# Moving the high/low split of the feature tile into the next tile's transpose phase, and redistributing the table lookups between tile and layer phases

A Trainium2 kernel in raw Bass, reviewed for correctness before it was run.

## The reference

~~~python
import numpy as np
import jax
import jax.numpy as jnp
def _softmax(x, axis=-1):
    return jax.nn.softmax(x, axis=axis)
def _gelu(x):
    return jax.nn.gelu(x, approximate=True)
def _silu(x):
    return jax.nn.silu(x)
def _sigmoid(x):
    return jax.nn.sigmoid(x)
def _layernorm(x, axis=-1, eps=1e-05):
    m = jnp.mean(x, axis=axis, keepdims=True)
    v = jnp.var(x, axis=axis, keepdims=True)
    return (x - m) / jnp.sqrt(v + eps)
def _scatter_add(tgt, idx, src, axis=0):
    return tgt.at[idx].add(src)
def _segment_sum(src, seg, n):
    return jax.ops.segment_sum(src, seg, n)
kernel_name = 'mk_dlrm_tower_d1_rec_r8_80108f'
def setup_inputs(seed: int=0):
    np.random.seed(seed)
    _w = jnp.asarray
    def _rec_inputs():
        import jax
        import jax.numpy as jnp
        _tk = jax.random.key(seed)
        ids = jnp.stack([jax.random.randint(jax.random.fold_in(_tk, 200 + f), (2048,), 0, v, jnp.int32) for f, v in enumerate([1250, 125000, 1000, 1000, 12500, 1000, 12500, 1000, 1250, 1000, 1250, 1250, 1250, 1000, 1250, 1250, 1250, 1000, 1000, 1000, 12500, 1000, 1000, 1250, 1250, 12500])], axis=1)
        tbl_0 = 0.05 * jax.random.normal(jax.random.fold_in(_tk, 500 + 0), (1250, 128), jnp.float32)
        tbl_1 = 0.05 * jax.random.normal(jax.random.fold_in(_tk, 500 + 1), (125000, 128), jnp.float32)
        tbl_2 = 0.05 * jax.random.normal(jax.random.fold_in(_tk, 500 + 2), (1000, 128), jnp.float32)
        tbl_3 = 0.05 * jax.random.normal(jax.random.fold_in(_tk, 500 + 3), (1000, 128), jnp.float32)
        tbl_4 = 0.05 * jax.random.normal(jax.random.fold_in(_tk, 500 + 4), (12500, 128), jnp.float32)
        tbl_5 = 0.05 * jax.random.normal(jax.random.fold_in(_tk, 500 + 5), (1000, 128), jnp.float32)
        tbl_6 = 0.05 * jax.random.normal(jax.random.fold_in(_tk, 500 + 6), (12500, 128), jnp.float32)
        tbl_7 = 0.05 * jax.random.normal(jax.random.fold_in(_tk, 500 + 7), (1000, 128), jnp.float32)
        tbl_8 = 0.05 * jax.random.normal(jax.random.fold_in(_tk, 500 + 8), (1250, 128), jnp.float32)
        tbl_9 = 0.05 * jax.random.normal(jax.random.fold_in(_tk, 500 + 9), (1000, 128), jnp.float32)
        tbl_10 = 0.05 * jax.random.normal(jax.random.fold_in(_tk, 500 + 10), (1250, 128), jnp.float32)
        tbl_11 = 0.05 * jax.random.normal(jax.random.fold_in(_tk, 500 + 11), (1250, 128), jnp.float32)
        tbl_12 = 0.05 * jax.random.normal(jax.random.fold_in(_tk, 500 + 12), (1250, 128), jnp.float32)
        tbl_13 = 0.05 * jax.random.normal(jax.random.fold_in(_tk, 500 + 13), (1000, 128), jnp.float32)
        tbl_14 = 0.05 * jax.random.normal(jax.random.fold_in(_tk, 500 + 14), (1250, 128), jnp.float32)
        tbl_15 = 0.05 * jax.random.normal(jax.random.fold_in(_tk, 500 + 15), (1250, 128), jnp.float32)
        tbl_16 = 0.05 * jax.random.normal(jax.random.fold_in(_tk, 500 + 16), (1250, 128), jnp.float32)
        tbl_17 = 0.05 * jax.random.normal(jax.random.fold_in(_tk, 500 + 17), (1000, 128), jnp.float32)
        tbl_18 = 0.05 * jax.random.normal(jax.random.fold_in(_tk, 500 + 18), (1000, 128), jnp.float32)
        tbl_19 = 0.05 * jax.random.normal(jax.random.fold_in(_tk, 500 + 19), (1000, 128), jnp.float32)
        tbl_20 = 0.05 * jax.random.normal(jax.random.fold_in(_tk, 500 + 20), (12500, 128), jnp.float32)
        tbl_21 = 0.05 * jax.random.normal(jax.random.fold_in(_tk, 500 + 21), (1000, 128), jnp.float32)
        tbl_22 = 0.05 * jax.random.normal(jax.random.fold_in(_tk, 500 + 22), (1000, 128), jnp.float32)
        tbl_23 = 0.05 * jax.random.normal(jax.random.fold_in(_tk, 500 + 23), (1250, 128), jnp.float32)
        tbl_24 = 0.05 * jax.random.normal(jax.random.fold_in(_tk, 500 + 24), (1250, 128), jnp.float32)
        tbl_25 = 0.05 * jax.random.normal(jax.random.fold_in(_tk, 500 + 25), (12500, 128), jnp.float32)
        _rk = jax.random.fold_in(_tk, 7)
        r_dense_features = -0.000520686 + 1.00062 * jax.random.normal(jax.random.fold_in(_rk, 101), (2048, 128), jnp.float32)
        W_top1 = 0.0405887 * jax.random.normal(jax.random.fold_in(_tk, 801), (607, 512), jnp.float32)
        W_top2 = 0.0441942 * jax.random.normal(jax.random.fold_in(_tk, 802), (512, 256), jnp.float32)
        W_top3 = 0.0625 * jax.random.normal(jax.random.fold_in(_tk, 803), (256, 1), jnp.float32)
        b_top1 = jnp.zeros((512,), jnp.float32)
        b_top2 = jnp.zeros((256,), jnp.float32)
        return (r_dense_features, ids, tbl_0, tbl_1, tbl_2, tbl_3, tbl_4, tbl_5, tbl_6, tbl_7, tbl_8, tbl_9, tbl_10, tbl_11, tbl_12, tbl_13, tbl_14, tbl_15, tbl_16, tbl_17, tbl_18, tbl_19, tbl_20, tbl_21, tbl_22, tbl_23, tbl_24, tbl_25, W_top1, b_top1, W_top2, b_top2, W_top3)
    r_dense_features, ids, tbl_0, tbl_1, tbl_2, tbl_3, tbl_4, tbl_5, tbl_6, tbl_7, tbl_8, tbl_9, tbl_10, tbl_11, tbl_12, tbl_13, tbl_14, tbl_15, tbl_16, tbl_17, tbl_18, tbl_19, tbl_20, tbl_21, tbl_22, tbl_23, tbl_24, tbl_25, W_top1, b_top1, W_top2, b_top2, W_top3 = _rec_inputs()
    def _L0_rec_setup():
        import jax, jax.numpy as jnp
        import numpy as np
        B, F, D = (2048, 26, 128)
        key = jax.random.key(seed)
        k1, k2 = jax.random.split(key)
        dense_features = jax.random.normal(k1, (B, D), dtype=jnp.float32)
        sparse_values = jax.random.normal(k2, (B, F, D), dtype=jnp.float32)
        return {'dense_features': dense_features, 'sparse_values': sparse_values}
    _L0_rec_all = _L0_rec_setup()
    _L0_rec_in = {k: v for k, v in _L0_rec_all.items() if k in ()}
    del _L0_rec_all
    return {'r_dense_features': r_dense_features, 'ids': ids, 'tbl_0': tbl_0, 'tbl_1': tbl_1, 'tbl_2': tbl_2, 'tbl_3': tbl_3, 'tbl_4': tbl_4, 'tbl_5': tbl_5, 'tbl_6': tbl_6, 'tbl_7': tbl_7, 'tbl_8': tbl_8, 'tbl_9': tbl_9, 'tbl_10': tbl_10, 'tbl_11': tbl_11, 'tbl_12': tbl_12, 'tbl_13': tbl_13, 'tbl_14': tbl_14, 'tbl_15': tbl_15, 'tbl_16': tbl_16, 'tbl_17': tbl_17, 'tbl_18': tbl_18, 'tbl_19': tbl_19, 'tbl_20': tbl_20, 'tbl_21': tbl_21, 'tbl_22': tbl_22, 'tbl_23': tbl_23, 'tbl_24': tbl_24, 'tbl_25': tbl_25, 'W_top1': W_top1, 'b_top1': b_top1, 'W_top2': W_top2, 'b_top2': b_top2, 'W_top3': W_top3}
def reference(r_dense_features, ids, tbl_0, tbl_1, tbl_2, tbl_3, tbl_4, tbl_5, tbl_6, tbl_7, tbl_8, tbl_9, tbl_10, tbl_11, tbl_12, tbl_13, tbl_14, tbl_15, tbl_16, tbl_17, tbl_18, tbl_19, tbl_20, tbl_21, tbl_22, tbl_23, tbl_24, tbl_25, W_top1, b_top1, W_top2, b_top2, W_top3):
    import jax
    import jax.numpy as jnp
    def _L0_rec_ref(dense_features, sparse_values):
        import jax, jax.numpy as jnp
        import numpy as np
        B, F, D = (2048, 26, 128)
        sd = jnp.einsum('bfd,bd->bf', sparse_values, dense_features)
        ss = jnp.einsum('bfd,bgd->bfg', sparse_values, sparse_values)
        iu, ju = jnp.triu_indices(F, k=1)
        pairs = ss[:, iu, ju]
        return jnp.concatenate([dense_features, sd, pairs], axis=1)
    e = jnp.stack([tbl_0[ids[:, 0]], tbl_1[ids[:, 1]], tbl_2[ids[:, 2]], tbl_3[ids[:, 3]], tbl_4[ids[:, 4]], tbl_5[ids[:, 5]], tbl_6[ids[:, 6]], tbl_7[ids[:, 7]], tbl_8[ids[:, 8]], tbl_9[ids[:, 9]], tbl_10[ids[:, 10]], tbl_11[ids[:, 11]], tbl_12[ids[:, 12]], tbl_13[ids[:, 13]], tbl_14[ids[:, 14]], tbl_15[ids[:, 15]], tbl_16[ids[:, 16]], tbl_17[ids[:, 17]], tbl_18[ids[:, 18]], tbl_19[ids[:, 19]], tbl_20[ids[:, 20]], tbl_21[ids[:, 21]], tbl_22[ids[:, 22]], tbl_23[ids[:, 23]], tbl_24[ids[:, 24]], tbl_25[ids[:, 25]]], axis=1)
    z = _L0_rec_ref(r_dense_features, e)
    z = z.reshape(z.shape[0], -1)
    h = jnp.concatenate([z, r_dense_features], axis=1)
    h = jnp.maximum(h @ W_top1 + b_top1, 0.0)
    h = jnp.maximum(h @ W_top2 + b_top2, 0.0)
    y = h @ W_top3
    return y
_drawn_inputs = setup_inputs
def setup_inputs(seed=0):
    import zlib
    import numpy as np
    out = dict(_drawn_inputs(seed))
    spreads = {'b_top1': (0.0, 0.1), 'b_top2': (0.0, 0.1)}
    factors = {}
    for name, (base, spread) in spreads.items():
        noise = np.random.default_rng([zlib.crc32(name.encode()), seed]).standard_normal(out[name].shape)
        drawn = base * np.exp(spread * noise) if base else spread * noise
        out[name] = jnp.asarray(drawn.astype(out[name].dtype))
    for name, factor in factors.items():
        out[name] = (out[name] * factor).astype(out[name].dtype)
    return out
~~~

## The kernel before

This version passed the check below.

~~~python
from contextlib import ExitStack
import concourse.bass as bass
from concourse import mybir
P = 128
Q = 32
F32 = mybir.dt.float32
F32R = mybir.dt.float32r
I32 = mybir.dt.int32
ACT = mybir.ActivationFunctionType
ALU = mybir.AluOpType
PICKED = (2, 3, 17, 18, 19, 21)
def runs(fields):
    out = []
    for at, f in enumerate(fields):
        if out and out[-1][1] + out[-1][2] == f:
            out[-1][2] += 1
        else:
            out.append([at, f, 1])
    return out
def part(n, places, i):
    return range(n * i // places, n * (i + 1) // places)
def dlrm_tower(nc, dense, ids, ids_t, tables, w_top1, b_top1, w_top2, b_top2, w_top3, out):
    B, D = dense.shape
    F = len(tables)
    NF = F + 1
    H1, H2 = w_top1.shape[1], w_top2.shape[1]
    U = 4
    BS = U * P
    BLOCKS = B // BS
    NG = 4
    NCOL = 28
    CH = NCOL // 4
    UG = 8
    UNITS = P // (NG * UG)
    N1, N2 = H1 // P, H2 // P
    turned = [f for f in range(NF) if f not in PICKED]
    TG = 4
    TGROUPS = -(-len(turned) // TG)
    NT = TGROUPS * U // 2
    NP = len(PICKED)
    V = tables[PICKED[0]].shape[0]
    VC = 8
    VP = V // VC
    RING = 4
    LOOKS = NP * VC
    TILE_LOOKS = LOOKS // 2 // U
    TILE_PLACES = 2 + UNITS
    LAYER_LOOKS = LOOKS - U * TILE_LOOKS
    L1_PLACES = 3
    LAYER_PLACES = 1 + N1 * L1_PLACES + 1 + N1 + 1
    assert all(tables[f].shape[0] == V for f in PICKED) and V == VC * VP and VP <= P and VC % RING == 0
    assert D == P and F < NCOL <= Q and B == BLOCKS * BS and TGROUPS * U % 2 == 0 and BLOCKS > 1
    with ExitStack() as ctx:
        def sb(name, shape, dt=F32):
            return ctx.enter_context(nc.sbuf_tensor(name, shape, dt))
        def psum(name, shape):
            return ctx.enter_context(nc.psum_tensor(name, shape, F32))
        def sem(name):
            return ctx.enter_context(nc.semaphore(name))
        ident = sb("ident", [P, P])
        ids_sb = sb("ids_sb", [P, B // P, F], I32)
        ids_now = sb("ids_now", [P, U, F], I32)
        rows = sb("rows", [P, U, len(turned), D])
        xt = sb("xt", [P, P, Q])
        looked = sb("looked", [P, 2, NP, BS])
        raw = sb("raw", [VP, 2, VC, D])
        tbl_hi = sb("tbl_hi", [VP, 2, VC, D], F32R)
        tbl_lo = sb("tbl_lo", [VP, 2, VC, D], F32R)
        ids_row = sb("ids_row", [P, 2, BS], I32)
        onehot = sb("onehot", [VP, RING, BS], F32R)
        row_no = sb("row_no", [P, VC])
        feat = sb("feat", [P, CH, P])
        feat_hi = sb("feat_hi", [P, CH, BS], F32R)
        feat_lo = sb("feat_lo", [P, CH, BS], F32R)
        x_hi = sb("x_hi", [P, BS], F32R)
        x_lo = sb("x_lo", [P, BS], F32R)
        w1_hi = sb("w1_hi", [P, CH, H1], F32R)
        w1_lo = sb("w1_lo", [P, CH, H1], F32R)
        w1x_hi = sb("w1x_hi", [P, H1], F32R)
        w1x_lo = sb("w1x_lo", [P, H1], F32R)
        w2 = sb("w2", [P, N1, H2])
        w3 = sb("w3", [P, N2])
        b1 = sb("b1", [P, N1])
        b2 = sb("b2", [P, N2])
        h1 = sb("h1", [P, N1, BS])
        h2 = sb("h2", [P, N2, BS])
        y = sb("y", [1, BS])
        late = U - 2
        assert 2 * len(turned) * D >= (CH + 2) * H1
        w1_raw = rows[:, late:U].rearrange("p u f d -> p (u f d)")[:, 0:(CH + 2) * H1]\
            .rearrange("p (c n) -> p c n", n=H1)
        ps_t = [psum(f"ps_t{i}", [P, TG * P]) for i in range(2)]
        ps_g = [psum(f"ps_g{i}", [P, UG, P]) for i in range(2)]
        ps_m, ps_l = psum("ps_m", [P, BS]), psum("ps_l", [P, BS])
        ident_zero, ident_ready = sem("ident_zero"), sem("ident_ready")
        row_no_ready = sem("row_no_ready")
        pads_ready = sem("pads_ready")
        w1_zero, w1_loaded, wx_loaded = sem("w1_zero"), sem("w1_loaded"), sem("wx_loaded")
        wx_summed, w1_hi_ready, w1_lo_ready = sem("wx_summed"), sem("w1_hi_ready"), sem("w1_lo_ready")
        wr_loaded = sem("wr_loaded")
        ids_loaded, ids_copied = sem("ids_loaded"), sem("ids_copied")
        tiles_begun = sem("tiles_begun")
        dense_loaded = [sem(f"dense_loaded{u}") for u in range(U)]
        gathered = [sem(f"gathered{u}") for u in range(U)]
        slot_free = sem("slot_free")
        raw_loaded = [sem(f"raw_loaded{i}") for i in range(2)]
        hi_ready, lo_ready = sem("hi_ready"), sem("lo_ready")
        onehot_ready = sem("onehot_ready")
        onehot_begun = sem("onehot_begun")
        l_ready, l_free = sem("l_ready"), sem("l_free")
        m_ready, m_free = sem("m_ready"), sem("m_free")
        filled = sem("filled")
        t_ready = [sem(f"t_ready{i}") for i in range(2)]
        t_free = [sem(f"t_free{i}") for i in range(2)]
        g_ready = sem("g_ready")
        g_free = [sem(f"g_free{i}") for i in range(2)]
        f_hi_ready, f_lo_ready = sem("f_hi_ready"), sem("f_lo_ready")
        y_stored = sem("y_stored")
        block = ctx.enter_context(nc.Block())
        def pair_row(a, b):
            return D + F + a * (F - 1) - a * (a - 1) // 2 + b - a - 1
        def before(k):
            return 2 if k >= 2 else k + NP - max(x for x in range(NP) if x % 2 == k % 2)
        def turns_done(i, s, u):
            return NT * s + len(range(i, TGROUPS * (u + 1), 2)) + 1
        def tile_looks(u, i):
            return [u * TILE_LOOKS + x for x in part(TILE_LOOKS, TILE_PLACES, i)]
        def layer_looks(i):
            return [U * TILE_LOOKS + x for x in part(LAYER_LOOKS, LAYER_PLACES, i)]
        @block.gpsimd
        def _(pool):
            pool.wait_ge(ident_zero, 1)
            nc.gpsimd.affine_select(out=ident[:, :], in_=ident[:, :], compare_op=ALU.not_equal, fill=1.0,
                                    base=0, pattern=[[-1, P]], channel_multiplier=1).then_inc(ident_ready, 1)
            nc.gpsimd.iota(row_no[:, :], pattern=[[1, VC]], base=0, channel_multiplier=VC,
                           allow_small_or_imprecise_dtypes=True).then_inc(row_no_ready, 1)
            pool.wait_ge(ids_loaded, 16)
            with pool.Fori(0, BLOCKS) as s:
                for u in range(U):
                    pool.wait_ge(slot_free, U * s + u + 1)
                    nc.gpsimd.tensor_copy(ids_now[:, u, :], ids_sb[:, U * s + u, :]).then_inc(ids_copied, 1)
                    pool.wait_ge(ids_copied, U * s + u + 1)
                    pool.sem_inc(tiles_begun, 1)
                    for at, f in enumerate(turned[:-1]):
                        pool.indirect_dma_start(
                            rows[:, u, at, :], None, tables[f],
                            bass.IndirectOffsetOnAxis(ids_now[:, u, f:f + 1], 0)).then_inc(gathered[u], 16)
        @block.sync
        def _(sp):
            def load_lookup(blk, k, first=False):
                b, f = k % 2, PICKED[k]
                if not (first and k < 2):
                    sp.wait_ge(onehot_ready, VC * (NP * blk + k - before(k) + 1))
                src = tables[f].rearrange("(p c) d -> p c d", c=VC)
                most = VP // 16 * 16
                sp.dma_start(raw[0:most, b], src[0:most]).then_inc(raw_loaded[b], 16)
                sp.dma_start(raw[most:VP, b], src[most:VP]).then_inc(raw_loaded[b], 16)
                sp.dma_start(ids_row[:, b, :], ids_t[f:f + 1, bass.ds(blk * BS, BS)].broadcast_to([P, BS]))\
                    .then_inc(raw_loaded[b], 16)
            sp.dma_start(ids_sb[:, :, :], ids.rearrange("(t p) f -> p t f", p=P)).then_inc(ids_loaded, 16)
            for k in range(NP):
                load_lookup(0, k, first=True)
            with sp.Fori(0, BLOCKS - 1) as s:
                for k in range(NP):
                    load_lookup(s + 1, k)
            sp.wait_ge(y_stored, 16 * (BLOCKS + 1))
        def move_transposed(eng, copy, parity, s, u, groups):
            for k in groups:
                m = TGROUPS * u + k
                if m % 2 != parity:
                    continue
                group = turned[TG * k:TG * k + TG]
                eng.wait_ge(t_ready[parity], NT * s + m // 2 + 1)
                for at, f, n in runs(group):
                    last = copy(xt[:, :, f:f + n],
                                ps_t[parity][:, at * P:(at + n) * P].rearrange("p (f b) -> p b f", f=n))
                last.then_inc(t_free[parity], 1)
        def move_gram(eng, copy, mine, quads, s, u, v):
            eng.wait_ge(g_ready, UNITS * (U * s + u) + v + 1)
            for q in quads:
                for j in range(4):
                    src = ps_g[v % 2][Q * q:Q * q + Q, :, q * NCOL:(q + 1) * NCOL]\
                        .rearrange("p i (c j) -> p j i c", j=4)[:, j]
                    b = v * NG * UG + q
                    dst = feat[Q * j:Q * j + Q, :, b:b + NG * (UG - 1) + 1:NG].rearrange("p c i -> p i c")
                    last = copy(dst, src)
            last.then_inc(g_free[mine], 1)
        @block.vector
        def _(dve):
            def move_looked(blk, k):
                dve.wait_ge(l_ready, NP * blk + k + 1)
                nc.vector.tensor_copy(looked[:, blk % 2, k, :], ps_l[:, :]).then_inc(l_free, 1)
            def make_onehots(blk, chunks):
                for x in chunks:
                    k, c = divmod(x, VC)
                    b = k % 2
                    if c == 0:
                        dve.wait_ge(hi_ready, NP * blk + k + 1)
                        nc.vector.tensor_tensor(tbl_lo[:, b], raw[:, b], tbl_hi[:, b].bitcast(F32),
                                                ALU.subtract).then_inc(lo_ready, 1)
                    dve.wait_ge(onehot_begun, LOOKS * blk + x + 1)
                    nc.vector.tensor_tensor(onehot[:, c % RING, :], ids_row[0:VP, b, :],
                                            row_no[0:VP, c:c + 1].broadcast_to([VP, BS]),
                                            ALU.is_equal).then_inc(onehot_ready, 1)
                    if c == 0 and k > 0:
                        move_looked(blk, k - 1)
            def block_steps(s, look):
                for u in range(U):
                    half = TGROUPS // 2
                    if look:
                        make_onehots(s + 1, tile_looks(u, 0))
                    move_transposed(dve, nc.vector.tensor_copy, 0, s, u, range(half))
                    if look:
                        make_onehots(s + 1, tile_looks(u, 1))
                    move_transposed(dve, nc.vector.tensor_copy, 0, s, u, range(half, TGROUPS))
                    dve.wait_ge(t_free[1], turns_done(1, s, u))
                    bs = slice(u * P, (u + 1) * P)
                    nc.vector.tensor_tensor(x_lo[:, bs], xt[:, :, F], x_hi[:, bs].bitcast(F32), ALU.subtract)
                    for v in range(UNITS):
                        if look:
                            make_onehots(s + 1, tile_looks(u, 2 + v))
                        move_gram(dve, nc.vector.tensor_copy, 0, (0, 1), s, u, v)
                    dve.wait_ge(f_hi_ready, U * s + u + 1)
                    nc.vector.tensor_tensor(feat_lo[:, :, bs], feat[:, :, :], feat_hi[:, :, bs].bitcast(F32),
                                            ALU.subtract).then_inc(f_lo_ready, 1)
                if look:
                    for i in range(LAYER_PLACES):
                        make_onehots(s + 1, layer_looks(i))
                    move_looked(s + 1, NP - 1)
                else:
                    for k, (dst, bias) in enumerate([(h1[:, 1], b1[:, 1:2]), (h1[:, 3], b1[:, 3:4]),
                                                     (h2[:, 1], b2[:, 1:2])]):
                        dve.wait_ge(l_ready, NP * BLOCKS + k + 1)
                        nc.vector.tensor_scalar(dst, ps_l[:, :], bias, 0.0, ALU.add, ALU.max)\
                            .then_inc(l_free, 1)
            nc.vector.memset(ident[:, :], 0.0).then_inc(ident_zero, 1)
            dve.sem_inc(slot_free, late)
            dve.sem_inc(t_free[0], 1)
            dve.sem_inc(g_free[0], 2)
            dve.sem_inc(l_free, 1)
            dve.sem_inc(onehot_begun, RING - 1)
            nc.vector.memset(w1_raw[:, 0:CH, :], 0.0).then_inc(w1_zero, 1)
            nc.vector.memset(xt[:, :, NF:Q], 0.0).then_inc(pads_ready, 1)
            dve.wait_ge(row_no_ready, 1)
            make_onehots(0, range(LOOKS // 2))
            dve.wait_ge(wx_loaded, 32)
            nc.vector.tensor_tensor(w1_raw[:, CH, :], w1_raw[:, CH, :], w1_raw[:, CH + 1, :], ALU.add)\
                .then_inc(wx_summed, 1)
            dve.wait_ge(w1_hi_ready, 2)
            nc.vector.tensor_tensor(w1_lo[:, :, :], w1_raw[:, 0:CH, :], w1_hi[:, :, :].bitcast(F32),
                                    ALU.subtract).then_inc(w1_lo_ready, 1)
            nc.vector.tensor_tensor(w1x_lo[:, :], w1_raw[:, CH, :], w1x_hi[:, :].bitcast(F32), ALU.subtract)\
                .then_inc(w1_lo_ready, 1)
            dve.wait_ge(w1_lo_ready, 2)
            dve.sem_inc(slot_free, U - late)
            make_onehots(0, range(LOOKS // 2, LOOKS))
            move_looked(0, NP - 1)
            dve.wait_ge(wr_loaded, 16 * (N1 + N2 + N2 + 1))
            with dve.Fori(0, BLOCKS - 1) as s:
                block_steps(s, True)
            block_steps(BLOCKS - 1, False)
        @block.scalar
        def _(act):
            def split_table(blk, k, first=False):
                b = k % 2
                act.wait_ge(raw_loaded[b], 48 * (len(range(b, NP, 2)) * blk + k // 2 + 1))
                if not (first and k < 2):
                    act.wait_ge(l_ready, NP * blk + k - before(k) + 1)
                nc.scalar.copy(tbl_hi[:, b], raw[:, b]).then_inc(hi_ready, 1)
            def split_tables(blk, chunks, first=False):
                for x in chunks:
                    if x % VC == VC // 2 and x // VC + 1 < NP:
                        split_table(blk, x // VC + 1, first)
            def load_dense(s, u):
                act.dma_start(rows[:, u, len(turned) - 1, :], dense[bass.ds(s * BS + u * P, P), :])\
                    .then_inc(dense_loaded[u], 16)
            def block_steps(s, look):
                if look:
                    split_table(s + 1, 0)
                for u in range(U):
                    bs = slice(u * P, (u + 1) * P)
                    for i in range(2):
                        if look:
                            split_tables(s + 1, tile_looks(u, i))
                    move_transposed(act, nc.scalar.copy, 1, s, u, range(TGROUPS - 2))
                    act.wait_ge(l_free, NP * (s + 1) + 1)
                    for at, f, n in runs(PICKED):
                        last = nc.scalar.copy(xt[:, :, f:f + n],
                                              looked[:, s % 2, at:at + n, bs].rearrange("p f b -> p b f"))
                    last.then_inc(filled, 1)
                    m = TGROUPS * (u + 1) - 1
                    at = len(turned) - 1 - TG * (TGROUPS - 1)
                    act.wait_ge(t_ready[m % 2], NT * s + m // 2 + 1)
                    nc.scalar.copy(x_hi[:, bs], ps_t[m % 2][:, at * P:(at + 1) * P])
                    move_transposed(act, nc.scalar.copy, 1, s, u, range(TGROUPS - 2, TGROUPS))
                    for v in range(UNITS):
                        if look:
                            split_tables(s + 1, tile_looks(u, 2 + v))
                        if v == 0:
                            if u > 0:
                                act.wait_ge(f_lo_ready, U * s + u)
                            elif not look:
                                act.wait_ge(f_lo_ready, U * s)
                        move_gram(act, nc.scalar.copy, 1, (2, 3), s, u, v)
                    for i in range(2):
                        act.wait_ge(g_free[i], UNITS * (U * s + u + 1) + 2)
                    nc.scalar.copy(feat_hi[:, :, bs], feat[:, :, :]).then_inc(f_hi_ready, 1)
                    if look:
                        load_dense(s + 1, u)
                outs = [(h1[:, n], b1[:, n:n + 1]) for n in range(N1)] + [(h2[:, n], b2[:, n:n + 1])
                                                                        for n in range(N2)]
                done = (N1 + N2 + 1) * s
                place = 0
                if look:
                    split_tables(s + 1, layer_looks(0))
                    place = 1
                for k, (dst, bias) in enumerate(outs):
                    if not look and k % 2:
                        continue
                    if look:
                        n = L1_PLACES if k < N1 else N1 // N2
                        if k == N1:
                            n += 1
                        for i in range(n):
                            split_tables(s + 1, layer_looks(place + i))
                        place += n
                    done = done + 1
                    act.wait_ge(m_ready, done)
                    nc.scalar.activation(dst, ps_m[:, :], ACT.Relu, bias=bias).then_inc(m_free, 1)
                if look:
                    split_tables(s + 1, layer_looks(place))
                    assert place + 1 == LAYER_PLACES
                act.wait_ge(m_ready, done + 1)
                act.wait_ge(y_stored, 16 * (s + 1))
                nc.scalar.copy(y[:, :], ps_m[0:1, :]).then_inc(m_free, 1)
                act.wait_ge(m_free, done + 2)
                act.dma_start(out[bass.ds(s * BS, BS), :].rearrange("b o -> o b"), y[:, :]).then_inc(y_stored, 16)
            act.sem_inc(t_free[1], 1)
            act.sem_inc(g_free[1], 2)
            act.sem_inc(m_free, 1)
            act.sem_inc(y_stored, 16)
            for u in range(late):
                load_dense(0, u)
            split_table(0, 0, first=True)
            act.dma_start(w1_raw[:, CH, :], w_top1[0:D, :]).then_inc(wx_loaded, 16)
            act.dma_start(w1_raw[:, CH + 1, :], w_top1[w_top1.shape[0] - D:, :]).then_inc(wx_loaded, 16)
            act.wait_ge(w1_zero, 1)
            for a in range(F - 1):
                c, j = a // 4, a % 4
                act.dma_start(w1_raw[Q * j + a + 1:Q * j + F, c, :],
                              w_top1[pair_row(a, a + 1):pair_row(a, F - 1) + 1, :]).then_inc(w1_loaded, 16)
            for j in range(4):
                n = len(range(j, F, 4))
                act.dma_start(w1_raw[Q * j + F:Q * j + F + 1, 0:n, :],
                              w_top1[D + j:D + F:4, :].unsqueeze(0)).then_inc(w1_loaded, 16)
            act.dma_start(w2[:, :, :], w_top2.rearrange("(k p) n -> p k n", p=P)).then_inc(wr_loaded, 16)
            for k in range(N2):
                act.dma_start(w3[:, k:k + 1], w_top3[k * P:(k + 1) * P, :]).then_inc(wr_loaded, 16)
            for k in range(N1):
                act.dma_start(b1[:, k:k + 1], b_top1[k * P:(k + 1) * P].unsqueeze(1)).then_inc(wr_loaded, 16)
            for k in range(N2):
                act.dma_start(b2[:, k:k + 1], b_top2[k * P:(k + 1) * P].unsqueeze(1)).then_inc(wr_loaded, 16)
            split_tables(0, range(LOOKS // 2), first=True)
            act.wait_ge(w1_loaded, 16 * (F - 1 + 4))
            nc.scalar.copy(w1_hi[:, :, :], w1_raw[:, 0:CH, :]).then_inc(w1_hi_ready, 1)
            act.wait_ge(wx_summed, 1)
            nc.scalar.copy(w1x_hi[:, :], w1_raw[:, CH, :]).then_inc(w1_hi_ready, 1)
            split_tables(0, range(LOOKS // 2, LOOKS), first=True)
            act.wait_ge(w1_lo_ready, 2)
            for u in range(late, U):
                load_dense(0, u)
            act.wait_ge(wr_loaded, 16 * (N1 + N2 + N2 + 1))
            with act.Fori(0, BLOCKS - 1) as s:
                block_steps(s, True)
            block_steps(BLOCKS - 1, False)
        @block.tensor
        def _(pe):
            def look_up(blk, chunks):
                for x in chunks:
                    k, c = divmod(x, VC)
                    b = k % 2
                    if c == 0:
                        pe.wait_ge(l_free, NP * blk + k + 1)
                        pe.wait_ge(lo_ready, NP * blk + k + 1)
                    pe.wait_ge(onehot_ready, LOOKS * blk + x + 1)
                    nc.tensor.matmul(ps_l[:, :], tbl_hi[:, b, c, :], onehot[:, c % RING, :],
                                     start=(c == 0), stop=False).then_inc(onehot_begun, 1)
                    last = nc.tensor.matmul(ps_l[:, :], tbl_lo[:, b, c, :], onehot[:, c % RING, :],
                                            start=False, stop=(c == VC - 1))
                    if c == VC - 1:
                        last.then_inc(l_ready, 1)
            def block_steps(s, look):
                for u in range(U):
                    pe.wait_ge(dense_loaded[u], 16 * (s + 1))
                    pe.wait_ge(gathered[u], 16 * (len(turned) - 1) * (s + 1))
                    for k in range(TGROUPS):
                        m = TGROUPS * u + k
                        pe.wait_ge(t_free[m % 2], NT * s + m // 2 + 1)
                        for i in range(min(TG, len(turned) - TG * k)):
                            last = nc.tensor.transpose(ps_t[m % 2][:, i * P:(i + 1) * P],
                                                       rows[:, u, TG * k + i, :], ident[:, :])
                        last.then_inc(t_ready[m % 2], 1)
                        if look and k == TGROUPS // 2 - 1:
                            look_up(s + 1, tile_looks(u, 0))
                    if look:
                        look_up(s + 1, tile_looks(u, 1))
                    for i in range(2):
                        pe.wait_ge(t_free[i], turns_done(i, s, u))
                    pe.wait_ge(filled, U * s + u + 1)
                    for v in range(UNITS):
                        for i in range(2):
                            pe.wait_ge(g_free[i], UNITS * (U * s + u) + v + 1)
                        for i in range(UG):
                            b = (v * UG + i) * NG
                            last = nc.tensor.matmul(ps_g[v % 2][:, i, 0:NG * NCOL], xt[:, b:b + NG, :],
                                                    xt[:, b:b + NG, 0:NCOL], start=True, stop=True)
                            if v == 0 and i == 0:
                                last.then_inc(slot_free, 1)
                        last.then_inc(g_ready, 1)
                        if look:
                            look_up(s + 1, tile_looks(u, 2 + v))
                place = 0
                count = [0, 0]
                def layer_place():
                    nonlocal place
                    if look:
                        look_up(s + 1, layer_looks(place))
                    place += 1
                def bank(k):
                    if look or k % 2 == 0:
                        pe.wait_ge(m_free, (N1 + N2 + 1) * s + count[0] + 1)
                        count[0] += 1
                        return ps_m, m_ready
                    pe.wait_ge(l_free, NP * BLOCKS + count[1] + 1)
                    count[1] += 1
                    return ps_l, l_ready
                def results_read():
                    pe.wait_ge(m_free, (N1 + N2 + 1) * s + count[0] + 1)
                    if not look:
                        pe.wait_ge(l_free, NP * BLOCKS + count[1] + 1)
                layer_place()
                pe.wait_ge(f_hi_ready, U * (s + 1))
                for n in range(N1):
                    ps, ready = bank(n)
                    ns = slice(n * P, (n + 1) * P)
                    passes = [(w1x_hi[:, ns], x_hi[:, :]), (w1x_lo[:, ns], x_hi[:, :]), (w1x_hi[:, ns], x_lo[:, :])]
                    for c in range(CH):
                        passes += [(w1_hi[:, c, ns], feat_hi[:, c, :]), (w1_lo[:, c, ns], feat_hi[:, c, :])]
                    first_lo = len(passes)
                    passes += [(w1_hi[:, c, ns], feat_lo[:, c, :]) for c in range(CH)]
                    for i, (w, a) in enumerate(passes):
                        if n == 0 and i == first_lo:
                            pe.wait_ge(f_lo_ready, U * (s + 1))
                        last = nc.tensor.matmul(ps[:, :], w, a, start=(i == 0), stop=(i == len(passes) - 1))
                        if i == len(passes) - 1:
                            last.then_inc(ready, 1)
                        if (i + 1) % (len(passes) // L1_PLACES) == 0:
                            layer_place()
                layer_place()
                results_read()
                for n in range(N2):
                    ps, ready = bank(N1 + n)
                    for k in range(N1):
                        last = nc.tensor.matmul(ps[:, :], w2[:, k, n * P:(n + 1) * P], h1[:, k, :],
                                                start=(k == 0), stop=(k == N1 - 1))
                        if k == N1 - 1:
                            last.then_inc(ready, 1)
                        if k % N2 == N2 - 1:
                            layer_place()
                for _ in range(LAYER_PLACES - place):
                    layer_place()
                results_read()
                ps, ready = bank(N1 + N2)
                for k in range(N2):
                    last = nc.tensor.matmul(ps[0:1, :], w3[:, k:k + 1], h2[:, k, :],
                                            start=(k == 0), stop=(k == N2 - 1))
                last.then_inc(ready, 1)
            look_up(0, range(LOOKS))
            pe.wait_ge(ident_ready, 1)
            pe.wait_ge(pads_ready, 1)
            pe.wait_ge(w1_lo_ready, 2)
            pe.wait_ge(wr_loaded, 16 * (N1 + N2 + N2 + 1))
            with pe.Fori(0, BLOCKS - 1) as s:
                block_steps(s, True)
            block_steps(BLOCKS - 1, False)
_TABLES = 26
_INS = (["r_dense_features", "ids"] + [f"tbl_{f}" for f in range(_TABLES)]
        + ["W_top1", "b_top1", "W_top2", "b_top2", "W_top3"])
def kernel(**inputs):
    import numpy as np
    import concourse.bacc as bacc
    from concourse.bass_utils import run_bass_kernel_spmd
    nc = bacc.Bacc("TRN2", target_bir_lowering=False, num_devices=1)
    given = {name: np.ascontiguousarray(inputs[name]) for name in _INS}
    given["ids_t"] = np.ascontiguousarray(given["ids"].T)
    arrays, ap = {}, {}
    for name, a in given.items():
        arrays[f"in_{name}"] = a
        ap[name] = nc.dram_tensor(f"in_{name}", a.shape, mybir.dt.from_np(a.dtype), kind="ExternalInput").ap()
    out = nc.dram_tensor("out_y", (given["ids"].shape[0], 1), F32, kind="ExternalOutput").ap()
    dlrm_tower(nc, ap["r_dense_features"], ap["ids"], ap["ids_t"], [ap[f"tbl_{f}"] for f in range(_TABLES)],
               ap["W_top1"], ap["b_top1"], ap["W_top2"], ap["b_top2"], ap["W_top3"], out)
    r = run_bass_kernel_spmd(nc, [arrays], core_ids=[0])
    return r.results[0]["out_y"]
~~~

## The change

The split of `feat` into `feat_hi` and `feat_lo` used to end every tile, so ScalarE and VectorE passed the data to each other while the next tile waited. The change defers each split into the following tile, where it overlaps that tile's transposes, and does the last split after the tile loop. The lookups for the next block are rebalanced, with four per tile and the remaining 32 spread over the layer phase. VectorE's evacuation of transposes is cut into three pieces around the one-hot work.

~~~diff
--- before.py
+++ after.py
@@ -42,9 +42,9 @@
     VC = 8
     VP = V // VC
     RING = 4
     LOOKS = NP * VC
-    TILE_LOOKS = LOOKS // 2 // U
+    TILE_LOOKS = 4
     TILE_PLACES = 2 + UNITS
     LAYER_LOOKS = LOOKS - U * TILE_LOOKS
     L1_PLACES = 3
     LAYER_PLACES = 1 + N1 * L1_PLACES + 1 + N1 + 1
@@ -204,28 +204,37 @@
                                             ALU.is_equal).then_inc(onehot_ready, 1)
                     if c == 0 and k > 0:
                         move_looked(blk, k - 1)
             def block_steps(s, look):
+                def split_feat(u):
+                    dve.wait_ge(f_hi_ready, U * s + u + 1)
+                    nc.vector.tensor_tensor(feat_lo[:, :, u * P:(u + 1) * P], feat[:, :, :],
+                                            feat_hi[:, :, u * P:(u + 1) * P].bitcast(F32),
+                                            ALU.subtract).then_inc(f_lo_ready, 1)
                 for u in range(U):
-                    half = TGROUPS // 2
+                    move_transposed(dve, nc.vector.tensor_copy, 0, s, u, range(2))
                     if look:
                         make_onehots(s + 1, tile_looks(u, 0))
-                    move_transposed(dve, nc.vector.tensor_copy, 0, s, u, range(half))
+                    move_transposed(dve, nc.vector.tensor_copy, 0, s, u, range(2, 4))
                     if look:
                         make_onehots(s + 1, tile_looks(u, 1))
-                    move_transposed(dve, nc.vector.tensor_copy, 0, s, u, range(half, TGROUPS))
+                    move_transposed(dve, nc.vector.tensor_copy, 0, s, u, range(4, TGROUPS))
+                    if u > 0:
+                        split_feat(u - 1)
                     dve.wait_ge(t_free[1], turns_done(1, s, u))
                     bs = slice(u * P, (u + 1) * P)
                     nc.vector.tensor_tensor(x_lo[:, bs], xt[:, :, F], x_hi[:, bs].bitcast(F32), ALU.subtract)
                     for v in range(UNITS):
                         if look:
                             make_onehots(s + 1, tile_looks(u, 2 + v))
+                        if u > 0 and v == 0:
+                            dve.wait_ge(f_lo_ready, U * s + u)
                         move_gram(dve, nc.vector.tensor_copy, 0, (0, 1), s, u, v)
-                    dve.wait_ge(f_hi_ready, U * s + u + 1)
-                    nc.vector.tensor_tensor(feat_lo[:, :, bs], feat[:, :, :], feat_hi[:, :, bs].bitcast(F32),
-                                            ALU.subtract).then_inc(f_lo_ready, 1)
                 if look:
-                    for i in range(LAYER_PLACES):
+                    make_onehots(s + 1, layer_looks(0))
+                split_feat(U - 1)
+                if look:
+                    for i in range(1, LAYER_PLACES):
                         make_onehots(s + 1, layer_looks(i))
                     move_looked(s + 1, NP - 1)
                 else:
                     for k, (dst, bias) in enumerate([(h1[:, 1], b1[:, 1:2]), (h1[:, 3], b1[:, 3:4]),
@@ -274,16 +283,23 @@
             def load_dense(s, u):
                 act.dma_start(rows[:, u, len(turned) - 1, :], dense[bass.ds(s * BS + u * P, P), :])\
                     .then_inc(dense_loaded[u], 16)
             def block_steps(s, look):
+                def split_feat(u):
+                    for i in range(2):
+                        act.wait_ge(g_free[i], UNITS * (U * s + u + 1) + 2)
+                    nc.scalar.copy(feat_hi[:, :, u * P:(u + 1) * P], feat[:, :, :]).then_inc(f_hi_ready, 1)
                 if look:
                     split_table(s + 1, 0)
                 for u in range(U):
                     bs = slice(u * P, (u + 1) * P)
                     for i in range(2):
                         if look:
                             split_tables(s + 1, tile_looks(u, i))
-                    move_transposed(act, nc.scalar.copy, 1, s, u, range(TGROUPS - 2))
+                    move_transposed(act, nc.scalar.copy, 1, s, u, range(2))
+                    if u > 0:
+                        split_feat(u - 1)
+                    move_transposed(act, nc.scalar.copy, 1, s, u, range(2, TGROUPS - 2))
                     act.wait_ge(l_free, NP * (s + 1) + 1)
                     for at, f, n in runs(PICKED):
                         last = nc.scalar.copy(xt[:, :, f:f + n],
                                               looked[:, s % 2, at:at + n, bs].rearrange("p f b -> p b f"))
@@ -298,16 +314,12 @@
                             split_tables(s + 1, tile_looks(u, 2 + v))
                         if v == 0:
                             if u > 0:
                                 act.wait_ge(f_lo_ready, U * s + u)
-                            elif not look:
-                                act.wait_ge(f_lo_ready, U * s)
                         move_gram(act, nc.scalar.copy, 1, (2, 3), s, u, v)
-                    for i in range(2):
-                        act.wait_ge(g_free[i], UNITS * (U * s + u + 1) + 2)
-                    nc.scalar.copy(feat_hi[:, :, bs], feat[:, :, :]).then_inc(f_hi_ready, 1)
                     if look:
                         load_dense(s + 1, u)
+                split_feat(U - 1)
                 outs = [(h1[:, n], b1[:, n:n + 1]) for n in range(N1)] + [(h2[:, n], b2[:, n:n + 1])
                                                                         for n in range(N2)]
                 done = (N1 + N2 + 1) * s
                 place = 0
~~~

## The check

The check is the build for the chip, then a run in the instruction-level simulator with its race detector on. The run must end, and the outputs must be finite and agree with the reference within bounds. The ways it can end:

A. it passes
B. a data race: two accesses to the same memory (SBUF, PSUM or DRAM) that nothing orders, a PSUM bank conflict among them
C. a semaphore race: a wait that different increments can meet, or an increment or clear that is not ordered with a wait and can change what the wait sees
D. deadlock or hang: instructions wait on each other for ever, whether the build finds the cycle, the simulator stops, or the run times out
E. NaN or inf turns up in an output or on the way
F. wrong values: finite, but they differ from the reference by more than the check allows
G. a read of memory that was never written or still holds another tile's data, or an access out of bounds
H. the build refuses the kernel: no space, an operand or instruction that the hardware rules do not allow, or a check of the builder such as low-precision accumulation
I. the chip stops the program with an error

## The review, before the run

Constants: U=4, BLOCKS=4, UNITS=4, TGROUPS=6, NT=12, NP=6, VC=8, LOOKS=48. Now TILE_LOOKS=4 and LAYER_LOOKS=32, with LAYER_PLACES=19.

**`feat`, the buffer most affected.**
- Both engines write it in `move_gram`. ScalarE reads it into `feat_hi`, and VectorE reads it into `feat_lo`.
- ScalarE's `split_feat(u-1)` waits for both `g_free[i]` at `UNITS*(U*s+u)+2`. That is the two initial credits plus every unit through tile u-1.
- VectorE's subtract waits for `f_hi_ready` at U*s+u.
- Refill at tile u>0: ScalarE waits `f_lo_ready, U * s + u` at v=0. VectorE now waits for the same value itself. The wait is needed because the subtract now follows the last transpose copy, so `g_ready` no longer implies that the subtract has finished.
- Refill at u=0: ScalarE's `elif not look` wait is gone. PE waits `f_lo_ready, U*(s+1)` before the low passes of n=0. The final matmul of n=0 then raises `m_ready`, and ScalarE waits for that before leaving the block. The loop trips s=1 and s=2 already relied on this chain. VectorE gets its order through the same PE wait and then `g_ready`.

**`feat_hi`, `feat_lo`, `x_hi`, `x_lo`.**
- ScalarE rewrites `feat_hi` in the next block only after the current block's `m_ready` waits. VectorE's `feat_lo` write follows through `f_hi_ready`.
- PE reads `x_lo` before its `f_lo_ready` wait. `x_lo` still precedes VectorE's gram copies, which ScalarE awaits through `g_free[0]` before the last `f_hi_ready`.
- Splits 0, 1 and 2 run in tiles 1 to 3 and split 3 runs after the loop. That makes four increments per block on each semaphore, as PE expects.

**Cycle within a tile.**
- ScalarE moves group 1, splits u-1, then moves groups 3 and 5. VectorE moves groups 0, 2 and 4, then splits.
- PE's group k needs only group k-2 moved. ScalarE's split needs only the previous tile's grams. VectorE's split needs only ScalarE's split, so no cycle forms.
- `xt` is still protected by `t_ready`, which follows the previous tile's grams in PE order.

**Lookup placement.**
- `part(4, 6, i)` gives nothing, {0}, {1}, nothing, {2}, {3}. All three engines use the same lists.
- Table 0 covers tiles 0 and 1; table 1 covers tiles 2 and 3.
- ScalarE splits table 1 at x=4 (start of tile 1) and table 2 at x=12 (start of tile 3). VectorE first needs them at x=8 and x=16.
- The table 2 reload needs table 0's one-hots, and the split needs `l_ready` for table 0. Both finish in tile 1.
- In the layer phase, tables 3, 4 and 5 are split at relative looks 4, 12 and 20, in places 2, 7 and 12. They are first used at 8, 16 and 24, in places 5, 10 and 14.
- Each split comes before ScalarE's `m_ready` wait for the layer group holding that place. The onehots and `l_ready` it needs come from earlier places that PE can reach.
- VectorE runs at most three looks ahead. `onehot_begun` at x+1 means the `tbl_hi` matmul of x-3 is done, which always lies at an earlier PE place.
- `move_looked(blk, 1)` now precedes `split_feat(U - 1)`. It waits for look 15, which PE issues in tile 3. PE's look 16 then gets `l_free` before its `f_hi_ready` wait.

**Last block.** There are no looks. VectorE runs `split_feat(3)` before waiting on `ps_l` results, so n=0 can finish.

**Other checks.**
- `load_dense(s+1, 3)` now precedes the final split, but ScalarE has already seen that tile's `g_ready`, so the transposes have read the row.
- PSUM stays at eight banks. Gram copies stay in separate quadrants: (0, 1) for VectorE and (2, 3) for ScalarE.
- No shape, dtype or allocation changes, and the arithmetic is the same.

**Least trusted:** the u=0 reuse of `feat` after the explicit wait was removed, because it rests on an indirect chain.

A 0.88, B 0.05, C 0.01, D 0.03, E 0.005, F 0.01, G 0.005, H 0.01, I 0.0

Forecast: A

## The result

The version passed the check.

## An earlier try

An earlier version of this change failed with a data race:

~~~text
RaceCondition: Single-core race (core 0)
WRITE(feat) without proper synchronization with prior op READ(feat) which is DVE instruction #114, but this WRITE is only synchronized with DVE instructions through #113.
Prior Instruction I-719 : DVE TensorTensor wait:S[f_hi_ready]>=R[DVE_tmp_716] out=[dt.float32r@feat_lo_set:[[3584, 128], [512, 7], [1, 128]]] in=[dt.float32@feat_set:[[896, 128], [1, 896]], dt.float32@feat_hi_set:[[3584, 128], [512, 7], [1, 128]]] op=AluOpType.subtract  update:S[f_lo_ready]++1
Current Instruction I-733 : DVE TensorCopy wait:S[g_ready]>=R[DVE_tmp_730] out=[dt.float32@feat_set:[[896, 32], [4, 8], [128, 7]]] in=[dt.float32@ps_g0_set:[[1024, 32], [128, 8], [4, 7]]] 
~~~

From that version to this one:

~~~diff
--- before.py
+++ after.py
@@ -226,6 +226,8 @@
                     for v in range(UNITS):
                         if look:
                             make_onehots(s + 1, tile_looks(u, 2 + v))
+                        if u > 0 and v == 0:
+                            dve.wait_ge(f_lo_ready, U * s + u)
                         move_gram(dve, nc.vector.tensor_copy, 0, (0, 1), s, u, v)
                 if look:
                     make_onehots(s + 1, layer_looks(0))
@@ -313,8 +315,6 @@
                         if v == 0:
                             if u > 0:
                                 act.wait_ge(f_lo_ready, U * s + u)
-                            elif not look:
-                                act.wait_ge(f_lo_ready, U * s)
                         move_gram(act, nc.scalar.copy, 1, (2, 3), s, u, v)
                     if look:
                         load_dense(s + 1, u)
~~~

## Which parts matter

Each of these was run through the same check:

- the change without its part at lines 222 to 227 (from `move_gram(dve, nc.vector.tensor_copy, 0, (0, 1), s, u, v)`) of the kernel before: failed with a data race ("RaceCondition: Single-core race (core 0) / WRITE(feat) without proper synchronization with prior op READ(feat) which is DVE instruction #115, but this WRITE is only synchronized with DVE instructions through #114. / Prior Instruction I-721 : DVE TensorTensor wait:S[f_hi_ready]>=R[DVE_tmp_701] out=[dt.float32r@feat_lo_set:[[3584, 128], [512, 7], [1, 128]]] in=[dt.float32@feat_set:[[896, 128], [1, 896]], dt.float32@feat_hi_set:[[3584, 128], [512, 7], [1, 128]]] op=AluOpType.subtract  update:S[f_lo_ready]++1")
- the change without its part at lines 302 to 310 (from `elif not look:`) of the kernel before: failed with a data race ("RaceCondition: Single-core race (core 0) / WRITE(feat_hi) without proper synchronization with prior op WRITE(feat_hi) which is Activation instruction #94, but this WRITE is only synchronized with Activation instructions through #93. / Prior Instruction I-1540 : ACT TensorCopy wait:S[g_free1]>=R[Activation_tmp_1536] out=[dt.float32r@feat_hi_set:[[3584, 128], [512, 7], [1, 128]]] in=[dt.float32@feat_set:[[896, 128], [1, 896]]]  update:S[f_hi_ready]++1")

## Why

**VectorE's own read and write of `feat`.** This was the riskiest place.
- In the old kernel the subtract into `feat_lo` ended the tile, so VectorE's transposed copies of the next tile came after it. PE awaits those copies through `t_free` before its gram matmuls. The `g_ready` that VectorE awaits in `move_gram` therefore already covered the subtract.
- The change puts `split_feat(u - 1)` after the last `move_transposed`. No increment that PE awaits before that tile's first `g_ready` now follows the subtract.
- The order now comes from VectorE waiting on its own increment: `if u > 0 and v == 0:` then `dve.wait_ge(f_lo_ready, U * s + u)`.
- The earlier try lacked that line and failed. Its message names the subtract as the prior READ(feat), DVE #114, and a `TensorCopy` waiting on `g_ready` as the WRITE, synchronised only through #113. Being on the same engine in program order did not count as ordering.

**What the two runs with a part left out show.**
- Leaving out the part at lines 222 to 227 gives the same READ/WRITE race on `feat`. That part also removes the old end-of-tile subtract and adds the last split, so the earlier try isolates the wait better.
- Leaving out the part at lines 302 to 310 keeps the old end-of-tile copy beside the deferred one and drops the last split. ScalarE then writes the same slice of `feat_hi` twice with no wait between that covers the first write, and the message is WRITE against WRITE on `feat_hi`. It shows that the old copy could not stay beside the deferred one as written. It does not test the removed `elif not look` wait alone.

**`feat` at u=0.**
- PE waits `f_lo_ready, U * (s + 1)` before the low passes of n=0, and the last of those passes raises the `ready` semaphore.
- ScalarE meets that in `act.wait_ge(m_ready, done)` before it leaves the block. VectorE meets it through the next block's `g_ready`.
- The earlier try still held the `elif not look` wait, and this version passes without it. The wait was therefore redundant for this check.

**Crossing between engines.** ScalarE's copy waits for both `g_free[i]` at `UNITS * (U * s + u + 1) + 2`. VectorE's subtract waits for `f_hi_ready` at `U * s + u + 1`. Waiting for `f_lo_ready` therefore covers both readers. A value one lower would be met by the previous split and would bring back the race (not run).

**Counts.** Three splits in tiles 1 to 3 and one after the loop give four increments per block, as PE's `U * (s + 1)` expects.

**Lookups.**
- Four per tile plus 32 in the layer phase is still 48, from the same lists on three engines.
- VectorE makes look 16 and runs `move_looked(blk, 1)` before `split_feat(U - 1)`. That gives PE the `l_free` it needs at `layer_place()`, ahead of its `f_hi_ready` wait.

**Not settled.** No run isolates the new `TILE_LOOKS`, the three-piece `move_transposed`, or the position of the last split. Those rest on the code and on the run passing as a whole.

## On a chip

The pass leaves open whether the chip gains the overlap that the move aims at, and whether float32r rounding there keeps the high/low split within bounds; nothing shown measures either. VectorE and ScalarE may read the same gram banks at once (each `ps_g` tensor spans two), in different quadrants, (0, 1) and (2, 3). The Trainium skill's page "PSUM — Partial Sum Buffer" reports such accesses clean on trn2.

## The review in hindsight

The forecast was right. The step that decided it was: "The wait is needed because the subtract now follows the last transpose copy, so `g_ready` no longer implies that the subtract has finished." The earlier try failed on exactly that pair of accesses.

The review also closed the removed `elif not look` wait by tracing `f_lo_ready` through PE to `m_ready`, and the passing run agrees. It named u=0 as the place deserving least trust. The failure shown lay at u>0, inside VectorE alone, where the review had already found the guarding line. That is a matter of emphasis and cost nothing.

## What to carry to other kernels

When an instruction moves later on its engine, list which later increments used to vouch for it. If the next access waits on a chain built from increments that now come earlier, that chain no longer covers it, even on the same engine. Add a wait on the moved instruction's own increment, with the value for that trip. When work is deferred, remove the old copy of it as well: a second write of the same slice on one engine, with no wait between that covered the first, was itself flagged as a race.
